# A change to a kernel

A Trainium2 kernel in raw Bass. Each change is traced through the code before it is run; then its result is given, and at the end why.

## The inputs

The reference program's inputs, by name, type and shape:

~~~text
L0_attn_x: float32 [4, 512, 256]
L0_attn_wq: float32 [256, 256]
L0_attn_bq: float32 [256]
L0_attn_wk: float32 [256, 256]
L0_attn_bk: float32 [256]
L0_attn_wv: float32 [256, 256]
L0_attn_bv: float32 [256]
L0_attn_wg: float32 [256, 256]
L0_attn_bg: float32 [256]
L0_attn_wo: float32 [256, 256]
L0_attn_bo: float32 [256]
L0_attn_gn_w: float32 [256]
L0_attn_gn_b: float32 [256]
L0_attn_gamma: float32 [16]
L0_ffn_gate_kernel: float32 [256, 8]
L0_ffn_w0_kernel: float32 [8, 256, 512]
L0_ffn_w1_kernel: float32 [8, 256, 512]
L0_ffn_wo_kernel: float32 [8, 512, 256]
L0_c: float32 [4, 256]
L0_wmod: float32 [256, 1536]
~~~

## The kernel

This version passes the check below. Parts that the changes do not touch are left out, as marked.

~~~python
from contextlib import ExitStack
import concourse.bass as bass
from concourse import mybir
F32 = mybir.dt.float32
I32 = mybir.dt.int32
U32 = mybir.dt.uint32
ALU = mybir.AluOpType
ACT = mybir.ActivationFunctionType
AX = mybir.AxisListType
P = 128
B, S, D = 4, 512, 256
H, DH = 16, 16
FT = D // P
HPT = H // FT
NC = S // P
NTOK = B * S
E, F = 8, 512
# ... lines 18 to 20 left out
COMB, TOK, BAT, ROW = D, D + E, D + E + 1, D + E + 2
# ... lines 22 to 24 left out
N_TILES = (NTOK * TOPK + E * (P - 1)) // P
EARLY = 10
# ... lines 27 to 33 stand in the diff
CREDIT = 2
class Ring:
    def __init__(self, items, banks, full, drained, later=()):
        self.names = [n for n, _ in items]
        self.who = [w for _, w in items]
        self.banks, self.full, self.drained, self.later = banks, full, drained, later
    def round(self, b, name):
        return b + 1 if name in self.later else b
    def bank(self, name):
        return self.banks[self.names.index(name) % 2]
    def filled(self, b, name):
        return self.round(b, name) * len(self.names) + (self.names.index(name) + 1)
    def drains(self, b, name):
        return self.count(self.round(b, name), self.names.index(name))
    def count(self, r, i):
        w = self.who[i]
        return self.drained[w], r * self.who.count(w) + (CREDIT + self.who[:i + 1].count(w))
    def free(self, b, name):
        i, r = self.names.index(name), self.round(b, name)
        if i >= 2:
            return self.count(r, i - 2)
        w = self.who[i - 2]
        return self.drained[w], r * self.who.count(w) + (CREDIT - (1 - i))
def adaln_block(nc, x, wq, bq, wk, bk, wv, bv, wg, bg, wo, bo, gn_w, gn_b, gamma,
                gate_k, w0, w1, wo_e, c, wmod, out):
    ctx = ExitStack()
    with ctx:
        def sb(name, shape, dt=F32):
            return ctx.enter_context(nc.sbuf_tensor(name, shape, dt))
        def sem(name):
            return ctx.enter_context(nc.semaphore(name))
# ... lines 65 to 69 left out
        wq_s, wk_s, wv_s, wg_s, wo_s = (sb(n, [P, FT, D]) for n in ("wq_s", "wk_s", "wv_s", "wg_s", "wo_s"))
# ... lines 71 to 76 left out
        bv_bc, bo_bc = sb("bv_bc", [P, D]), sb("bo_bc", [P, D])
        gam_bc = sb("gam_bc", [P, H])
        ident, tri, ones, blk, blkavg = (sb(n, [P, P]) for n in ("ident", "tri", "ones", "blk", "blkavg"))
# ... lines 80 to 91 left out
        st1, mv1 = sb("st1", [P, B * NC, 6]), sb("mv1", [P, B * NC, 2])
        ve1, rs1 = sb("ve1", [P, B * NC]), sb("rs1", [P, B * NC])
        xn = sb("xn", [P, NC, D])
        hT = sb("hT", [P, FT, S])
        qT, kT, qd = sb("qT", [P, FT, S]), sb("kT", [P, FT, S]), sb("qd", [P, FT, S])
        qx = sb("qx", [P, FT, HPT * P])
        vx = sb("vx", [P, NC, 2 * D])
# ... lines 99 to 108 left out
        st2, mv2, ve2, rs2 = sb("st2", [P, NC, 6]), sb("mv2", [P, NC, 2]), sb("ve2", [P, NC]), sb("rs2", [P, NC])
        h2 = sb("h2", [P, NC, ROW])
        h2T = hT
# ... lines 112 to 116 left out
        lg, mx, ix = sb("lg", [P, NC, E]), sb("mx", [P, NC, 8]), sb("ix", [P, NC, 8], U32)
# ... lines 118 to 140 left out
        ps = [ctx.enter_context(nc.psum_tensor(f"ps{i}", [P, 512], F32)) for i in range(8)]
# ... lines 142 to 146 left out
        front = Ring(FRONT, [ps[4], ps[5]], sem("front_full"), {"act": sem("front_act"), "dve": sem("front_dve")})
        tail = Ring(TAIL, [ps[6], ps[7]], sem("tail_full"), {"act": sem("tail_act"), "dve": sem("tail_dve")},
                    LATER)
# ... lines 150 to 161 left out
        scored, masked, pv_done, state_up = sems("scored masked pv_done state_up")
# ... lines 163 to 175 left out
        N_FRONT_CHAIN, N_TAIL_CHAIN = 4, 45
# ... lines 177 to 183 left out
        def run_steps(eng, step, first=0):
# ... lines 185 to 193 left out
            for i in range(EARLY + 4 * loops, N_TILES + 2):
                step(i, i)
        def table(i):
            return tabi[0] if isinstance(i, int) and i < EARLY else tabi[1]
        def heads(ap, pairs):
            base = [list(d) for d in ap.ap]
            return bass.AP(ap.tensor, ap.offset, [base[0], [4 * DH, pairs], [3 * DH, 2], [1, DH]])
        x_v = x.rearrange("b (t p) d -> b p t d", p=P)
        out_v = out[0:NTOK, :].rearrange("(b t p) d -> b p t d", p=P, t=NC)
        wk_v = lambda w: w.rearrange("(k p) n -> p k n", p=P)
        col = lambda v: v.rearrange("(k p) -> p k", p=P)
        wmod_v = wk_v(wmod)
        we_v = [(0, w0, FT, F), (FT * F, w1, FT, F), (2 * FT * F, wo_e, KF, D)]
        w0e = lambda e, k: we[:, e, k * F:(k + 1) * F]
        def h2T_bank(b, ft):
            return ps[7] if isinstance(b, int) and b == B - 1 else tail.bank(f"h2T{ft}")
        def wait(eng, pair):
            eng.wait_ge(pair[0], pair[1])
        def settle(eng, pairs, passed):
            for s, v in pairs:
                eng.wait_ge(s, v)
            eng.sem_inc(passed, 1)
# ... lines 216 to 287 left out
        def _(pool):
            g = nc.gpsimd
            for t, value in ((ident[:, :], 0.0), (tri[:, :], 1.0), (blk[:, :], 1.0), (hmask[:, :], 1.0),
                             (tmpl[:, :], 0.0)):
                last = g.memset(t, value)
# ... lines 293 to 318 left out
            def expand_q(b, c):
                if c == 0:
                    wait(pool, front.drains(b, "q0"))
                pool.wait_ge(scored, grp(b, 4 + 4 * (c - 1) + 2))
                q = qT[:, 0, c * P:(c + 1) * P].unsqueeze(1).broadcast_to([P, HPT, P])
                m = hmask[:, :].unsqueeze(2).broadcast_to([P, HPT, P])
                g.tensor_tensor(qx[:, 0, :].rearrange("p (h n) -> p h n", h=HPT), q, m, ALU.mult).then_inc(qx_pool, 1)
# ... lines 326 to 328 left out
            def modulate(b):
# ... lines 330 to 336 left out
                g.tensor_tensor(hv, hv, gsc[:, bass.ds(b, 1), D:2 * D].broadcast_to([P, NC, D]),
                                ALU.add).then_inc(h2_ready, 1)
            def scatter(b, tiles):
                if 0 in tiles:
                    settle(pool, [(idx_ready, b + 1), (row_ready, b + 1)], pool_passed)
                for t in tiles:
                    for k in range(TOPK):
                        g.indirect_dma_start(routed, bass.IndirectOffsetOnAxis(ap=idx[:, k, t:t + 1], axis=0),
                                             h2[:, t, :], None).then_inc(scattered, 16)
            def scatter_done(b):
                pool.wait_ge(scattered, 16 * (TOPK * NC) * b + 16 * (TOPK * NC))
                pool.sem_inc(h2_free, 1)
# ... lines 349 to 351 left out
            pool.sem_inc(h2_free, 1)
            pool.wait_ge(const_ready, CONSTS)
            expand_q(0, 0)
            pool.wait_ge(var1, 2)
            power(rs1[:, NC:B * NC], ve1[:, NC:B * NC], (B - 1) * NC, rstd1)
            for c in range(1, NC):
                expand_q(0, c)
            pool.wait_ge(gsc_in, 16)
            with pool.Fori(0, B - 1) as b:
                group_power(b)
                expand_q(b + 1, 0)
# ... lines 363 to 371 stand in the diff
                g.indirect_dma_start(gbr[s % 2], None, gb_dram, bass.IndirectOffsetOnAxis(
                    ap=meta[s % 4][:, BAT - D:BAT - D + 1].bitcast(I32), axis=0)).then_inc(gbr_in[s % 2], 16)
            def add_rows(i, s, first=False, last=False):
                if not last:
                    fetch_gb(i + 1, s + 1)
                if not first:
                    pool.wait_ge(added, 16 * i)
                    pool.sem_inc(added_ok, 1)
                settle(pool, [(y_done, i + 3)], pool_passed)
                g.indirect_dma_start(out, bass.IndirectOffsetOnAxis(
                    ap=meta[s % 4][:, TOK - D:TOK - D + 1].bitcast(I32), axis=0), ey[s % 2], None,
                    compute_op=ALU.add).then_inc(added, 16)
            pool.sem_inc(added_ok, 4)
# ... lines 385 to 403 left out
        def _(act):
# ... lines 405 to 416 left out
            def features(b):
                for ft in range(FT):
                    act.wait_ge(front.full, front.filled(b, f"hT{ft}"))
                    a.activation(hT[:, ft, :], front.bank(f"hT{ft}")[:, :], ACT.Identity,
                                 scale=ca1T[:, ft, bass.ds(b, 1)], bias=saT[:, ft, bass.ds(b, 1)])\
                        .then_inc(front.drained["act"], 1)
            def bias(b, n, dst, vec):
                for ft in range(FT):
                    act.wait_ge(front.full, front.filled(b, f"{n}{ft}"))
                    a.activation(dst[:, ft, :], front.bank(f"{n}{ft}")[:, :], ACT.Identity,
                                 bias=vec[:, ft:ft + 1]).then_inc(front.drained["act"], 1)
            def gate(b):
                for ft in range(FT):
                    act.wait_ge(front.full, front.filled(b, f"g{ft}"))
                    a.activation(z[:, ft, :], front.bank(f"g{ft}")[:, :], ACT.Identity,
                                 bias=bg_s[:, ft:ft + 1]).then_inc(z_ready, 1)
                    a.activation(th[:, ft, :], front.bank(f"g{ft}")[:, :], ACT.Tanh, scale=0.5,
                                 bias=bgh_s[:, ft:ft + 1]).then_inc(front.drained["act"], 1)
            def expand_q(b, c):
                if c == 0:
                    wait(act, front.drains(b, "q1"))
                act.wait_ge(scored, grp(b, 4 + 4 * (c - 1) + 4))
                for h in range(HPT):
                    a.activation(qx[:, 1, h * P:(h + 1) * P], qT[:, 1, c * P:(c + 1) * P], ACT.Copy,
                                 scale=hmask[:, h:h + 1]).then_inc(qx_act, 1)
# ... lines 442 to 444 left out
                    a.activation(ro[:, ft, :], ret[ft][:, :], ACT.Identity, scale=gA[:, ft:ft + 1],
                                 bias=gB[:, ft:ft + 1]).then_inc(ro_ready, 1)
            def h2_features(b):
                for ft in range(FT):
                    act.wait_ge(tail.full, tail.filled(b, f"h2T{ft}"))
                    a.copy(h2T[:, ft, :], h2T_bank(b, ft)[:, :]).then_inc(tail.drained["act"], 1)
            def top_tanh(b):
                act.wait_ge(vd_ready, b + 1)
                a.activation(vt[:, :], vd[:, :], ACT.Tanh, scale=0.5).then_inc(vt_ready, 1)
            act.sem_inc(tail.drained["act"], CREDIT + 2)
            act.sem_inc(front.drained["act"], CREDIT)
            act.sem_inc(ro_ready, 2)
# ... lines 457 to 461 left out
            act.wait_ge(bgh_ready, 1)
            gate(0)
# ... lines 464 to 471 stand in the diff
                group_normed(b)
                bias(b + 1, "k", kT, bk_s)
                gate(b + 1)
                expand_q(b + 1, 0)
# ... lines 476 to 483 stand in the diff
                act.wait_ge(it_full, i + 3)
                act.wait_ge(dn_full, i + 1)
                a.copy(eit[s % 2], ps[5][:, :].rearrange("p (k n) -> p k n", k=KF)).then_inc(it_act, 1)
# ... lines 487 to 490 left out
            def act_step(i, s):
                if not (isinstance(i, int) and not 0 <= i - 1 < N_TILES):
                    turn_back(i - 1, s - 1)
                if not (isinstance(i, int) and i >= N_TILES):
# ... lines 495 to 504 left out
        def _(dve):
            v = nc.vector
            class Chain:
# ... lines 508 to 511 left out
                def inc(self, ins):
                    ins.then_inc(self.s, 1)
                    self.k += 1
                def value(self):
                    return self.s, self.b * self.per + self.k
                def wait(self):
                    dve.wait_ge(*self.value())
# ... lines 519 to 521 left out
                def end(self):
                    assert self.k == self.per, (self.s, self.k)
            setup, ln1, fr, tl, tb = (Chain(setup_chain, 0), Chain(ln1_chain, 0), Chain(front_chain, N_FRONT_CHAIN),
# ... lines 525 to 554 left out
            def normed(b):
                for t in range(NC):
                    v.tensor_scalar(xn[:, t, :], tile_of_x(NC * b + t), mv1[:, bass.ds(NC * b + t, 1), 0],
                                    rs1[:, bass.ds(NC * b + t, 1)], ALU.subtract, ALU.mult).then_inc(xn_ready, 1)
# ... lines 559 to 576 left out
            v.tensor_copy(gve[:, :], ones[:, 0:FT]).then_inc(modrow_ready, 1)
# ... lines 578 to 595 left out
            dve.sem_inc(front.drained["dve"], CREDIT)
            dve.sem_inc(tail.drained["dve"], CREDIT)
            dve.sem_inc(masked, 2)
            dve.sem_inc(setup_done, 1)
            for b in range(1, B):
                dve.wait_ge(x_in[b], 16)
            norm_stats(ln1, NC, (B - 1) * NC, NC, st1, mv1, ve1, var1)
            def decay_q(b):
                for ft in range(FT):
                    wait(dve, front.drains(b, f"q{ft}"))
                    v.tensor_tensor(qd[:, ft, :].rearrange("p (c n) -> p c n", c=NC),
# ... lines 607 to 641 stand in the diff
                                    blk[:, :].unsqueeze(1).broadcast_to([P, FT, P]),
                                    ALU.mult).then_inc(tail.drained["dve"], 1)
                    if c:
                        wait(dve, tail.drains(b, n))
                        if c > 1:
                            dve.wait_ge(state_up, 4 * b + 2)
                        for ft in range(FT):
                            v.scalar_tensor_tensor(out=state[:, ft, :], in0=state[:, ft, :],
                                                   scalar=qdec[:, ft, P:P + 1], in1=stt[:, ft, :],
                                                   op0=ALU.mult, op1=ALU.add).then_inc(state_up, 1)
                for g in range(4):
                    n = 4 * c + g
                    dve.wait_ge(scored, grp(b, n) + (4 + 1))
                    dve.wait_ge(pv_done, grp(b, n) + 1)
# ... lines 656 to 663 stand in the diff
                for ft in range(FT):
                    tl.inc(v.bn_stats(gst[:, ft, :], ret[ft][:, :]))
                settle(dve, [tl.value()], dve_passed)
                tl.inc(v.bn_aggr(gmv[:, 0, :], gst[:, 0, :]))
                v.bn_aggr(gmv[:, 1, :], gst[:, 1, :]).then_inc(gn_stat, 1)
                dve.wait_ge(gn_full, b + 1)
                gb_ = tail.bank("gn")
# ... lines 671 to 673 left out
                dve.wait_ge(tail.full, tail.filled(b, "gn"))
                v.scalar_tensor_tensor(out=gve[:, :], in0=gb_[:, 8:8 + FT], scalar=EPS, in1=gav[:, :, 1],
                                       op0=ALU.add, op1=ALU.add).then_inc(tail.drained["dve"], 1)
# ... lines 677 to 689 left out
            def attention_out(b):
                for n, t0 in (("wo01", 0), ("wo23", 2)):
                    dve.wait_ge(tail.full, tail.filled(b, n))
                    att = tail.bank(n)[:, :].rearrange("p (t d) -> p t d", t=2)
                    tl.link(v.tensor_tensor(att, att, bo_bc[:, :].unsqueeze(1).broadcast_to([P, 2, D]), ALU.add))
                    tl.link(v.tensor_tensor(att, att, gsc[:, bass.ds(b, 1), 0:D].broadcast_to([P, 2, D]), ALU.mult))
                    xv = xs[:, bass.ds(NC * b + t0, 2), :]
                    v.tensor_tensor(xv, xv, att, ALU.add).then_inc(tail.drained["dve"], 1)
            def second_stats(b):
                settle(dve, [tail.drains(b, "wo23")], dve_passed)
                norm_stats(tl, NC * b, NC, 0, st2, mv2, ve2, var2)
            def second_norm(b):
                dve.wait_ge(rstd2, b + 1)
                dve.wait_ge(h2_free, b + 1)
# ... lines 704 to 710 stand in the diff
                settle(dve, [tail.drains(b, "logits")], dve_passed)
                for t in range(NC):
# ... lines 713 to 718 stand in the diff
                tl.link(v.tensor_copy(ixf[:, :, :], ix[:, :, 0:TOPK]))
                for k in range(TOPK):
                    tl.inc(v.tensor_tensor(oh[:, k, :, :], erow[:, :].unsqueeze(1).broadcast_to([P, NC, E]),
# ... lines 722 to 727 stand in the diff
                                     batid[:, bass.ds(NC * b, NC)]))
                dve.wait_ge(vt_ready, b + 1)
                for k, sg in ((0, 0.25), (1, -0.25)):
                    tl.inc(v.tensor_scalar(pk[:, k, :], vt[:, :], sg, 0.25, ALU.mult, ALU.add))
                tl.wait()
                for k in range(TOPK):
                    tl.inc(v.tensor_tensor(cmb[:, k, :, :], oh[:, k, :, :],
                                           pk[:, k, :].unsqueeze(2).broadcast_to([P, NC, E]), ALU.mult))
                tl.wait()
                v.tensor_tensor(h2[:, :, COMB:COMB + E], cmb[:, 0, :, :], cmb[:, 1, :, :],
                                ALU.add).then_inc(row_ready, 1)
            def places(b):
                dve.wait_ge(tail.full, tail.filled(b, "rank"))
                rk = tail.bank("rank")
                for t in range(NC):
                    tl.link(v.tensor_tensor(carry[:, t + 1, :], carry[:, t, :],
# ... lines 744 to 749 stand in the diff
                    tl.inc(v.tensor_tensor(posk[:, k, :, :], oh[:, k, :, :], pos[:, :, :], ALU.mult))
                tl.wait()
                tl.link(v.tensor_reduce(posf[:, :, :], posk[:, :, :, :], AX.X, ALU.add))
# ... lines 753 to 779 stand in the diff
                    tb.link(v.tensor_tensor(padr[:, :], carry[0:1, 0, :], ebase[0:1, :], ALU.add))
                    v.tensor_copy(padi[:, :], padr[:, :]).then_inc(pad_ready, 1)
                else:
                    tb.link(v.memset(done[:, :], 0.0))
                    v.tensor_scalar(base0[:, :], ecol[:, :], float(REGION), float(-PAD_ROW), ALU.mult, ALU.add)\
                        .then_inc(pad_early, 1)
            def tiles_before(rnd):
                dve.wait_ge(table_pe, 3 * rnd + 1)
                tb.link(v.tensor_scalar(cnti[:, :], table_ps[0:E, 0:1], float(P - 1) * rnd, None, ALU.add))
                tb.link(v.tensor_scalar(cnti[:, :], cnti[:, :], 7, None, ALU.logical_shift_right))
                tb.link(v.tensor_copy(tlf[:, :], cnti[:, :]))
                v.tensor_tensor(tls[:, :], tlf[:, :], done[:, :], ALU.subtract).then_inc(tls_ready, 1)
            def tile_columns(rnd):
                dve.wait_ge(table_pe, 3 * rnd + 2)
                dve.wait_ge(tls_ready, 2 * rnd + 1)
                tb.link(v.tensor_scalar(stc[:, :], table_ps[0:E, 1:2], float(EARLY * rnd), None, ALU.add))
                tb.inc(v.tensor_tensor(enc[:, :], stc[:, :], tls[:, :], ALU.add))
                tb.link(v.scalar_tensor_tensor(out=bas[:, :], in0=stc[:, :], scalar=float(-P), in1=base0[:, :],
                                               op0=ALU.mult, op1=ALU.add))
                tb.inc(v.tensor_scalar(ge, tile_f[:, :], stc[:, 0:1], None, ALU.is_ge))
                tb.link(v.scalar_tensor_tensor(out=bas[:, :], in0=done[:, :], scalar=float(P), in1=bas[:, :],
                                               op0=ALU.mult, op1=ALU.add))
                tb.inc(v.scalar_tensor_tensor(out=ine, in0=tile_f[:, :], scalar=enc[:, 0:1], in1=ge,
                                              op0=ALU.is_lt, op1=ALU.mult))
                tb.link(v.tensor_scalar(row0, tile_f[:, :], float(P), bas[:, 0:1], ALU.mult, ALU.add))
                if not rnd:
                    tb.link(v.tensor_scalar(done[:, :], stc[:, :], -1.0, float(EARLY), ALU.mult, ALU.add))
                    tb.link(v.scalar_tensor_tensor(out=done[:, :], in0=done[:, :], scalar=0.0, in1=tls[:, :],
                                                   op0=ALU.max, op1=ALU.min))
                tb.link(v.tensor_tensor(tab[:, 0, :], row0, ine, ALU.mult))
                v.tensor_scalar(tab[:, 1, :], ine, ecol[:, 0:1], None, ALU.mult).then_inc(tls_ready, 1)
            def table_rows(rnd):
                dve.wait_ge(table_pe, 3 * rnd + 3)
                if rnd:
                    tb.link(v.tensor_copy(tabi[1][:, :, 0:EARLY], tabi[0][:, :, 0:EARLY]))
                lo, hi = (EARLY, N_TILES) if rnd else (0, EARLY)
                v.tensor_scalar(tabi[rnd][:, 0, lo:hi], table_ps[0:1, 128 + lo:128 + hi], float(PAD_ROW), None,
                                ALU.add).then_inc(tab_ready, 1)
                v.tensor_copy(tabi[rnd][:, 1, lo:hi], table_ps[0:1, 128 + N_TILES + lo:128 + N_TILES + hi])\
                    .then_inc(tab_ready, 1)
                dve.wait_ge(tab_ready, 2 * rnd + 2)
# ... lines 821 to 825 left out
            def silu_mul(i, s):
                dve.wait_ge(th_done, i + 1)
                v.scalar_tensor_tensor(out=eth[s % 2], in0=eth[s % 2], scalar=1.0, in1=up_ps[s % 2][0][:, :],
                                       op0=ALU.add, op1=ALU.mult).then_inc(in_done, 1)
# ... lines 830 to 842 left out
            def dve_step(i, s):
                const = isinstance(i, int)
# ... lines 845 to 852 left out
            b = B - 1
            dve.sem_inc(row_used, 2)
# ... lines 855 to 863 stand in the diff
            silu_mul(0, 0)
            hidden(0, 0)
            attention_out(b)
            wait(dve, tail.drains(b, "wo23"))
            dve.sem_inc(tail.drained["dve"], 1)
            silu_mul(1, 1)
            take_rows(2, 2)
            second_stats(b)
            second_norm(b)
# ... lines 873 to 882 stand in the diff
                elif i == 6:
                    tile_columns(1)
                elif i == 7:
                    table_rows(1)
            run_steps(dve, dve_step, first=8)
        @block.tensor
        def _(pe):
            mm, tr = nc.tensor.matmul, nc.tensor.transpose
            pe.wait_ge(silu_ready, 1)
            pe.wait_ge(const_ready, CONSTS)
            for k in range(FT):
                last = tr(ps[4][:, k * B:(k + 1) * B], c_t[:, k * P:(k + 1) * P], ident[0:B, 0:B])
            last.then_inc(setup_pe, 1)
            pe.wait_ge(silu_ready, 2)
            pe.wait_ge(wmod_in, 16)
            for m in range(2 * FT):
                for k in range(FT):
                    last = mm(ps[5][:, m * B:(m + 1) * B], wmod_s[:, k, m * P:(m + 1) * P], siluT[:, k, :],
                              start=k == 0, stop=k == FT - 1)
            last.then_inc(setup_pe, 1)
            for m in range(2):
                for k in range(FT):
                    last = mm(ps[2 + m][0:B, :], siluT[:, k, :], wmod_s[:, k, 512 * (m + 1):512 * (m + 2)],
                              start=k == 0, stop=k == FT - 1)
            last.then_inc(setup_pe, 1)
            pe.sem_inc(scored, 4)
            pe.sem_inc(pv_done, 4)
            pe.wait_ge(modT_ready, 2)
            def turn_x(b):
                for ft in range(FT):
                    n = f"hT{ft}"
                    if ft == 0:
                        pe.wait_ge(xn_ready, NC * b + NC)
                    wait(pe, front.free(b, n))
                    for t in range(NC):
                        last = tr(front.bank(n)[:, t * P:(t + 1) * P], xn[:, t, ft * P:(ft + 1) * P], ident[:, :])
                    last.then_inc(front.full, 1)
            def project(b, w, s, tiles=range(FT)):
                for ft in tiles:
                    n = f"{w}{ft}"
                    wait(pe, front.free(b, n))
                    for k in range(FT):
# ... lines 925 to 938 stand in the diff
                    for c in range(m):
                        for ft in range(FT):
# ... lines 941 to 952 stand in the diff
                        if isinstance(b, int) and b == 0:
# ... lines 954 to 959 stand in the diff
                if c < NC - 1:
                    n = f"st{c}"
                    wait(pe, tail.free(b, n))
                    for ft in range(FT):
# ... lines 964 to 969 stand in the diff
                        pe.wait_ge(qx_pool, NC * b + (c + 1))
                    elif g == 2:
                        pe.wait_ge(qx_act, NC * HPT * b + HPT * (c + 1))
                    pe.wait_ge(masked, grp(b, n) + 1)
                    mm(sc[n % 2][:, :], kT[:, ft, cs], qx[:, ft, (g % 2) * 512:(g % 2 + 1) * 512],
                       start=True, stop=True).then_inc(scored, 1)
                if between is not None:
                    between()
                for g in range(4):
                    n, ft = 4 * c + g, g // 2
                    pe.wait_ge(masked, grp(b, n) + (1 + 2))
                    for i in range(4):
                        j, q = (4 * (g % 2) + i) // 2, i % 2
                        at = ft * D + j * 4 * DH + q * 2 * DH
                        last = mm(ret[ft][32 * j:32 * j + 32, cs], vx[:, c, at:at + 2 * DH],
                                  sm[:, g, i * P:(i + 1) * P], start=c == 0 and q == 0, stop=q == 1,
                                  skip_group_check=True)
                    last.then_inc(pv_done, 1)
            def average(b):
                pe.wait_ge(gn_stat, b + 1)
                wait(pe, tail.free(b, "gn"))
                mm(tail.bank("gn")[:, 0:2 * FT], blkavg[:, :], gmv[:, :, :].rearrange("p k m -> p (k m)"),
                   start=True, stop=True).then_inc(gn_full, 1)
            def average_dev(b):
                pe.wait_ge(gn_dev, b + 1)
                mm(tail.bank("gn")[:, 8:8 + FT], blkavg[:, :], gd2[:, :], start=True, stop=True)\
                    .then_inc(tail.full, 1)
            def out_rows(b):
                pe.wait_ge(prod_ready, 2 * b + 2)
                for n, t0 in (("wo01", 0), ("wo23", 2)):
                    wait(pe, tail.free(b, n))
                    for t in range(2):
                        for k in range(FT):
                            last = mm(tail.bank(n)[:, t * D:(t + 1) * D], ro[:, k, (t0 + t) * P:(t0 + t + 1) * P],
                                      wo_s[:, k, :], start=k == 0, stop=k == FT - 1)
                    last.then_inc(tail.full, 1)
            def turn_h2(b):
                pe.wait_ge(h2_ready, b + 1)
                for ft in range(FT):
                    n = f"h2T{ft}"
                    wait(pe, tail.free(b, n))
                    if isinstance(b, int) and b == B - 1 and ft:
                        wait(pe, tail.drains(b, "h2T0"))
                    for t in range(NC):
                        last = tr(h2T_bank(b, ft)[:, t * P:(t + 1) * P], h2[:, t, ft * P:(ft + 1) * P], ident[:, :])
                    last.then_inc(tail.full, 1)
            def router(b):
                wait(pe, tail.free(b, "logits"))
                wait(pe, tail.drains(b, "h2T1"))
                for t in range(NC):
                    for k in range(FT):
                        last = mm(tail.bank("logits")[:, t * E:(t + 1) * E], h2T[:, k, t * P:(t + 1) * P],
                                  gate_s[:, k, :], start=k == 0, stop=k == FT - 1)
                last.then_inc(tail.full, 1)
            def rank(b):
                wait(pe, tail.free(b, "rank"))
                pe.wait_ge(msk_ready, b + 1)
                mv = msk[:, :, :].rearrange("p t e -> p (t e)")
                mm(tail.bank("rank")[:, 0:NC * E], tri[:, :], mv, start=True, stop=True)
                mm(tail.bank("rank")[:, 64:64 + NC * E], ones[:, :], mv, start=True, stop=True).then_inc(tail.full, 1)
# ... lines 1030 to 1062 stand in the diff
                else:
                    pe.wait_ge(pad_early, 1)
                mm(table_ps[0:E, 0:1], carry[:, 0, :], ident[:, 0:1], start=True, stop=True).then_inc(table_pe, 1)
            def firsts(rnd):
                pe.wait_ge(tls_ready, 2 * rnd + 1)
                mm(table_ps[0:E, 1:2], tri[0:E, 0:E], tls[:, :], start=True, stop=True).then_inc(table_pe, 1)
            def fold(rnd):
                pe.wait_ge(tls_ready, 2 * rnd + 2)
                mm(table_ps[0:1, 128:128 + 2 * N_TILES], ones[0:E, 0:1], tab[:, :, :].rearrange("e a n -> e (a n)"),
# ... lines 1072 to 1074 left out
            def turn_rows(i, s):
# ... lines 1076 to 1078 left out
                for k in range(FT):
                    last = tr(ps[4][:, k * P:(k + 1) * P], rows[s % 2][:, k * P:(k + 1) * P], ident[:, :])
                last.then_inc(rt_full, 1)
            def up(i, s, e, which, done):
                for k in range(FT):
                    last = mm(up_ps[s % 2][which][:, :], rT[s % 2][:, k, :],
                              weights(e, (which * FT + k) * F, F), start=k == 0, stop=k == FT - 1)
                last.then_inc(done, 1)
            def turn_hidden(i, s):
                pe.wait_ge(in_done, 2 * i + 6)
                pe.wait_ge(it_act, i + 1)
                for k in range(KF):
                    last = tr(ps[5][:, k * P:(k + 1) * P], ein[s % 2][:, k * P:(k + 1) * P], ident[:, :])
                last.then_inc(it_full, 1)
            def down(i, s):
# ... lines 1094 to 1096 left out
                for k in range(KF):
                    last = mm(down_ps, eit[s % 2][:, k, :], weights(e, 2 * FT * F + k * D, D),
                              start=k == 0, stop=k == KF - 1)
                last.then_inc(dn_full, 1)
            def pe_step(i, s, between=None, before_down=None):
                const = isinstance(i, int)
                here = not (const and i >= N_TILES)
                before = not (const and not 0 <= i - 1 < N_TILES)
# ... lines 1105 to 1109 left out
                if between is not None:
                    between()
                if before:
# ... lines 1113 to 1117 left out
                if before_down is not None:
                    before_down()
                if before:
# ... lines 1121 to 1129 stand in the diff
            pe.sem_inc(dn_full, 2)
            average(b)
# ... lines 1132 to 1135 left out
            def out_drained():
                wait(pe, tail.drains(b, "wo23"))
                pe.sem_inc(tail.full, 1)
            pe_step(1, 1, before_down=out_drained)
            pe_step(2, 2)
            turn_h2(b)
            pe_step(3, 3, between=lambda: router(b))
            def last_rank():
                wait(pe, tail.drains(b, "logits"))
                pe.sem_inc(tail.full, 1)
                rank(b)
            pe_step(4, 4, between=last_rank)
            pe_step(5, 5, between=lambda: counts(1))
            pe_step(6, 6, between=lambda: firsts(1))
            pe_step(7, 7, between=lambda: fold(1))
# ... lines 1151 to 1169 left out
~~~

## The check

Each version is built for the chip and then run in the instruction-level simulator with its race detector on. The run must end, and the outputs must be finite and agree with the reference within bounds. A version can fail by a data race, a semaphore race, a deadlock, NaN or inf, wrong values, a read of memory that it has not written, or a refusal by the build. The simulator fills memory that was never written with NaN and refuses most reads of bytes that still belong to an earlier tile.

## Change 1, to the kernel above

~~~diff
--- before.py
+++ after.py
@@ -27,7 +27,7 @@
 assert EARLY <= ((B - 1) * S * TOPK - E * (P - 1)) // P
 WE = FT * F * 2 + KF * D
 FRONT = [("hT0", "act"), ("hT1", "act"), ("q0", "act"), ("q1", "act"), ("k0", "act"), ("k1", "act"),
-         ("g0", "act"), ("g1", "act"), ("v01", "dve"), ("v23", "dve"), ("kd01", "dve"), ("kd2", "dve")]
+         ("kd01", "dve"), ("kd2", "dve"), ("g0", "act"), ("g1", "act"), ("v01", "dve"), ("v23", "dve")]
 TAIL = [("st0", "dve"), ("h2T0", "act"), ("h2T1", "act"), ("logits", "dve"), ("st1", "dve"), ("rank", "dve"),
         ("st2", "dve"), ("gn", "dve"), ("wo01", "dve"), ("wo23", "dve")]
 LATER = ("h2T0", "h2T1", "logits", "rank")
@@ -363,9 +363,8 @@
                 modulate(b)
                 expand_q(b + 1, 1)
                 expand_q(b + 1, 2)
-                scatter(b, (0,))
                 expand_q(b + 1, 3)
-                scatter(b, (1, 2, 3))
+                scatter(b, range(NC))
                 scatter_done(b)
             def fetch_gb(i, s):
                 settle(pool, [(row_used, i + 3), (y_done, i + 1)], pool_passed)
@@ -464,8 +463,8 @@
             act.wait_ge(const_ready, CONSTS)
             expand_q(0, 0)
             expand_q(0, 1)
+            expand_q(0, 2)
             with act.Fori(0, B - 1) as b:
-                expand_q(b, 2)
                 expand_q(b, 3)
                 features(b + 1)
                 bias(b + 1, "q", qT, bq_s)
@@ -476,8 +475,8 @@
                 expand_q(b + 1, 1)
                 h2_features(b)
                 top_tanh(b)
+                expand_q(b + 1, 2)
             b = B - 1
-            expand_q(b, 2)
             expand_q(b, 3)
             act.sem_inc(it_act, 1)
             def turn_back(i, s):
@@ -607,35 +606,37 @@
                                     qT[:, ft, :].rearrange("p (c n) -> p c n", c=NC),
                                     qdec[:, ft, 0:P].unsqueeze(1).broadcast_to([P, NC, P]),
                                     ALU.mult).then_inc(qd_ready, 1)
-            def gates_and_rows(b):
+            def gates(b):
                 fr.start(b)
                 for ft in range(FT):
                     wait(dve, front.drains(b, f"g{ft}"))
                     zv = z[:, ft, :]
                     fr.inc(v.scalar_tensor_tensor(out=zv, in0=th[:, ft, :], scalar=1.0, in1=zv,
                                                   op0=ALU.add, op1=ALU.mult))
-                for n, t0 in (("v01", 0), ("v23", 2)):
-                    dve.wait_ge(front.full, front.filled(b, n))
-                    for t in range(2):
-                        ins = v.tensor_tensor(heads(vx[:, t0 + t, :], H // 2),
-                                              front.bank(n)[:, t * D:(t + 1) * D].rearrange("p (j q d) -> p j q d", q=2, d=DH),
-                                              bv_bc[:, :].rearrange("p (j q d) -> p j q d", q=2, d=DH), ALU.add)
-                        if t:
-                            ins.then_inc(front.drained["dve"], 1)
-                        else:
-                            fr.inc(ins)
+            def rows_v(b, n, t0):
+                dve.wait_ge(front.full, front.filled(b, n))
+                for t in range(2):
+                    ins = v.tensor_tensor(heads(vx[:, t0 + t, :], H // 2),
+                                          front.bank(n)[:, t * D:(t + 1) * D].rearrange("p (j q d) -> p j q d", q=2, d=DH),
+                                          bv_bc[:, :].rearrange("p (j q d) -> p j q d", q=2, d=DH), ALU.add)
+                    if t:
+                        ins.then_inc(front.drained["dve"], 1)
+                    else:
+                        fr.inc(ins)
+            def rows_k(b):
                 for n, c0, m in (("kd01", 0, 2), ("kd2", 2, 1)):
                     dve.wait_ge(front.full, front.filled(b, n))
                     v.tensor_tensor(kd[:, c0:c0 + m, :].rearrange("p c (h d) -> p c h d", d=DH),
                                     front.bank(n)[:, 0:m * D].rearrange("p (c h d) -> p c h d", c=m, d=DH),
                                     kdec[:, :].unsqueeze(1).unsqueeze(3).broadcast_to([P, m, H, DH]),
                                     ALU.mult).then_inc(front.drained["dve"], 1)
-                fr.end()
-            def chunk_dve(b, c, between=None):
+            def chunk_dve(b, c, between={}):
                 if c < NC - 1:
                     n = f"st{c}"
                     dve.wait_ge(tail.full, tail.filled(b, n))
                     if c == 1 and isinstance(b, int) and b == 0:
+                        dve.sem_inc(tail.drained["dve"], 1)
+                    if c == 2 and isinstance(b, int) and b == 0:
                         dve.sem_inc(tail.drained["dve"], 1)
                     dst = stt if c else state
                     v.tensor_tensor(dst[:, :, :], tail.bank(n)[:, 0:D].rearrange("p (k n) -> p k n", k=FT),
@@ -656,8 +657,8 @@
                     v.tensor_tensor(sm[:, g, :], sc[n % 2][:, :],
                                     dmask[:, 4 * g:4 * g + 4, :].rearrange("p h n -> p (h n)"),
                                     ALU.mult).then_inc(masked, 1)
-                    if g == 1 and between is not None:
-                        between()
+                    for step in between.get(g, ()):
+                        step()
             def group_norm(b, between=None):
                 tl.start(b)
                 settle(dve, [(pv_done, grp(b, 4 * NC) + 4)], dve_passed)
@@ -704,7 +705,7 @@
                 for t in range(NC):
                     v.tensor_scalar(h2[:, t, 0:D], tile_of_x(NC * b + t), mv2[:, t, 0:1], rs2[:, t:t + 1],
                                     ALU.subtract, ALU.mult).then_inc(h2n_ready, 1)
-            def choose(b):
+            def choose_top(b):
                 dve.wait_ge(tail.full, tail.filled(b, "logits"))
                 v.tensor_copy(lg[:, :, :], tail.bank("logits")[:, 0:NC * E].rearrange("p (t e) -> p t e", e=E))\
                     .then_inc(tail.drained["dve"], 1)
@@ -713,6 +714,7 @@
                     tl.inc(v.max(mx[:, t, :], lg[:, t, :]))
                 tl.wait()
                 v.tensor_tensor(vd[:, :], mx[:, :, 0], mx[:, :, 1], ALU.subtract).then_inc(vd_ready, 1)
+            def choose_places(b):
                 for t in range(NC):
                     tl.inc(v.max_index(ix[:, t, :], mx[:, t, :], lg[:, t, :]))
                 tl.wait()
@@ -722,6 +724,7 @@
                                            ixf[:, :, k:k + 1].broadcast_to([P, NC, E]), ALU.is_equal))
                 tl.wait()
                 v.tensor_tensor(msk[:, :, :], oh[:, 0, :, :], oh[:, 1, :, :], ALU.add).then_inc(msk_ready, 1)
+            def choose_weights(b):
                 tl.inc(v.tensor_copy(h2[:, :, TOK:TOK + 1].rearrange("p t a -> p (t a)").bitcast(I32),
                                      tokid[:, bass.ds(NC * b, NC)]))
                 tl.inc(v.tensor_copy(h2[:, :, BAT:BAT + 1].rearrange("p t a -> p (t a)").bitcast(I32),
@@ -744,6 +747,7 @@
                                             rk[:, 64 + E * t:64 + E * t + E], ALU.add))
                 v.tensor_tensor(pos[:, :, :], rk[:, 0:NC * E].rearrange("p (t e) -> p t e", e=E),
                                 carry[:, 0:NC, :], ALU.add).then_inc(tail.drained["dve"], 1)
+            def rows_of_tokens(b):
                 wait(dve, tail.drains(b, "rank"))
                 tl.link(v.tensor_tensor(pos[:, :, :], pos[:, :, :], ebase[:, :].unsqueeze(1).broadcast_to([P, NC, E]), ALU.add))
                 for k in range(TOPK):
@@ -753,27 +757,43 @@
                 v.tensor_copy(idx[:, :, :], posf[:, :, :]).then_inc(idx_ready, 1)
                 tl.link(v.tensor_copy(carry[:, 0, :], carry[:, NC, :]))
                 tl.end()
+            def normed_next(b):
+                dve.wait_ge(state_up, 4 * (b - 1) + 4)
+                normed(b)
+            def chunks_0_to_2(b, before=None):
+                if before is None:
+                    for c in range(3):
+                        chunk_dve(b, c)
+                    return
+                chunk_dve(b, 0)
+                chunk_dve(b, 1, {1: [lambda: choose_top(before)],
+                                 3: [lambda: choose_places(before)]})
+                chunk_dve(b, 2, {0: [lambda: places(before)], 2: [lambda: choose_weights(before)],
+                                 3: [lambda: rows_of_tokens(before)]})
             decay_q(0)
-            gates_and_rows(0)
-            chunk_dve(0, 0)
-            chunk_dve(0, 1)
-            dve.sem_inc(tail.drained["dve"], 1)
+            rows_k(0)
+            gates(0)
+            rows_v(0, "v01", 0)
+            rows_v(0, "v23", 2)
+            fr.end()
+            chunks_0_to_2(0)
             dve.wait_ge(rstd1, 2)
             dve.wait_ge(gsc_in, 16)
             with dve.Fori(0, B - 1) as b:
-                chunk_dve(b, 2)
-                chunk_dve(b, 3, between=lambda: normed(b + 1))
+                normed_next(b + 1)
+                chunk_dve(b, 3)
                 group_norm(b)
                 decay_q(b + 1)
                 gated(b)
                 attention_out(b)
+                rows_k(b + 1)
                 second_stats(b)
-                gates_and_rows(b + 1)
+                gates(b + 1)
+                rows_v(b + 1, "v01", 0)
                 second_norm(b)
-                chunk_dve(b + 1, 0)
-                choose(b)
-                chunk_dve(b + 1, 1)
-                places(b)
+                rows_v(b + 1, "v23", 2)
+                fr.end()
+                chunks_0_to_2(b + 1, b)
             tb.start(0)
             def tiles_of_experts(rnd):
                 if rnd:
@@ -855,9 +875,8 @@
             dve.sem_inc(in_done, 4)
             dve.sem_inc(y_done, 2)
             tiles_of_experts(0)
-            chunk_dve(b, 2, between=lambda: tiles_before(0))
-            tile_columns(0)
-            chunk_dve(b, 3, between=lambda: table_rows(0))
+            chunk_dve(b, 3, {0: [lambda: tiles_before(0)], 2: [lambda: tile_columns(0)]})
+            table_rows(0)
             group_norm(b, between=lambda: take_rows(0, 0))
             take_rows(1, 1)
             gated(b)
@@ -873,10 +892,13 @@
             for i in range(2, 8):
                 dve_step(i, i)
                 if i == 3:
-                    choose(b)
+                    choose_top(b)
+                    choose_places(b)
+                    choose_weights(b)
                     dve.sem_inc(tail.drained["dve"], 1)
                 elif i == 4:
                     places(b)
+                    rows_of_tokens(b)
                     tiles_of_experts(1)
                 elif i == 5:
                     tiles_before(1)
@@ -925,14 +947,7 @@
                         last = mm(front.bank(n)[:, :], s[:, k, ft * P:(ft + 1) * P], hT[:, k, :],
                                   start=k == 0, stop=k == FT - 1)
                     last.then_inc(front.full, 1)
-            def rows_v_k(b):
-                for n, t0 in (("v01", 0), ("v23", 2)):
-                    wait(pe, front.free(b, n))
-                    for t in range(2):
-                        for k in range(FT):
-                            last = mm(front.bank(n)[:, t * D:(t + 1) * D], hT[:, k, (t0 + t) * P:(t0 + t + 1) * P],
-                                      wv_s[:, k, :], start=k == 0, stop=k == FT - 1)
-                    last.then_inc(front.full, 1)
+            def rows_k(b):
                 wait(pe, front.drains(b, "k1"))
                 for n, c0, m in (("kd01", 0, 2), ("kd2", 2, 1)):
                     wait(pe, front.free(b, n))
@@ -941,12 +956,20 @@
                             last = tr(front.bank(n)[:, c * D + ft * P:c * D + (ft + 1) * P],
                                       kT[:, ft, (c0 + c) * P:(c0 + c + 1) * P], ident[:, :])
                     last.then_inc(front.full, 1)
-            def chunk_pe(b, c, between=None):
+            def rows_v(b):
+                for n, t0 in (("v01", 0), ("v23", 2)):
+                    wait(pe, front.free(b, n))
+                    for t in range(2):
+                        for k in range(FT):
+                            last = mm(front.bank(n)[:, t * D:(t + 1) * D], hT[:, k, (t0 + t) * P:(t0 + t + 1) * P],
+                                      wv_s[:, k, :], start=k == 0, stop=k == FT - 1)
+                    last.then_inc(front.full, 1)
+            def chunk_pe(b, c, between=None, before_scores=None):
                 cs = slice(c * P, (c + 1) * P)
                 if c == 0:
                     pe.wait_ge(ro_ready, 2 * b + 2)
                     pe.wait_ge(qd_ready, 2 * b + 2)
-                    wait(pe, front.drains(b, "kd2"))
+                    wait(pe, front.drains(b, "v01"))
                 else:
                     if c == 1:
                         wait(pe, tail.drains(b, "st0"))
@@ -954,6 +977,10 @@
                             pe.sem_inc(tail.full, 3)
                     else:
                         pe.wait_ge(state_up, 4 * b + 2 * (c - 1))
+                    if c == 2:
+                        wait(pe, front.drains(b, "v23"))
+                        if isinstance(b, int) and b == 0:
+                            pe.sem_inc(tail.full, 1)
                     for ft in range(FT):
                         mm(ret[ft][:, cs], state[:, ft, :], qd[:, ft, cs], start=True, stop=False,
                            skip_group_check=True)
@@ -964,6 +991,8 @@
                         last = mm(tail.bank(n)[:, ft * P:(ft + 1) * P], kd[:, c, ft * P:(ft + 1) * P],
                                   heads(vx[:, c, ft * D:(ft + 1) * D], HPT // 2), start=True, stop=True)
                     last.then_inc(tail.full, 1)
+                if before_scores is not None:
+                    before_scores()
                 for g in range(4):
                     n, ft = 4 * c + g, g // 2
                     if g == 0:
@@ -1030,33 +1059,32 @@
             turn_x(0)
             wait(pe, front.drains(0, "hT1"))
             pe.wait_ge(w_in, 16 * 4)
-            for w, s in (("q", wq_s), ("k", wk_s), ("g", wg_s)):
-                project(0, w, s)
-            rows_v_k(0)
+            project(0, "q", wq_s)
+            project(0, "k", wk_s)
+            rows_k(0)
+            project(0, "g", wg_s)
+            rows_v(0)
             pe.wait_ge(setup_done, 1)
-            chunk_pe(0, 0)
-            chunk_pe(0, 1)
-            wait(pe, tail.drains(0, "st1"))
-            pe.sem_inc(tail.full, 1)
+            for c in range(3):
+                chunk_pe(0, c)
             pe.wait_ge(wo_in, 16 * 2)
             with pe.Fori(0, B - 1) as b:
-                chunk_pe(b, 2)
-                chunk_pe(b, 3)
-                turn_x(b + 1)
+                chunk_pe(b, 3, between=lambda: turn_x(b + 1))
+                wait(pe, front.drains(b + 1, "hT1"))
+                project(b + 1, "q", wq_s, [0])
                 average(b)
-                wait(pe, front.drains(b + 1, "hT1"))
-                project(b + 1, "q", wq_s)
+                project(b + 1, "q", wq_s, [1])
                 average_dev(b)
-                project(b + 1, "k", wk_s, [0])
+                project(b + 1, "k", wk_s)
                 out_rows(b)
-                project(b + 1, "k", wk_s, [1])
+                rows_k(b + 1)
                 project(b + 1, "g", wg_s)
-                rows_v_k(b + 1)
+                rows_v(b + 1)
                 chunk_pe(b + 1, 0)
                 turn_h2(b)
                 router(b)
                 chunk_pe(b + 1, 1)
-                rank(b)
+                chunk_pe(b + 1, 2, before_scores=lambda: rank(b))
             def counts(rnd):
                 if rnd:
                     pe.wait_ge(pad_ready, 1)
@@ -1121,9 +1149,8 @@
                     down(i - 1, s - 1)
             b = B - 1
             counts(0)
-            chunk_pe(b, 2, between=lambda: firsts(0))
+            chunk_pe(b, 3, between=lambda: firsts(0))
             fold(0)
-            chunk_pe(b, 3)
             pe.wait_ge(tab_ready, 2)
             pe.wait_ge(we_in, 16 * 3 * E)
             pe.sem_inc(it_full, 2)
~~~

### Trace

1. Hunks in order.
   - FRONT: `kd01`, `kd2` move ahead of `g0`, `g1`, `v01`, `v23`. TAIL and LATER stand unchanged in context.
   - Pool: one scatter call after `expand_q(b + 1, 3)`.
   - ACT: `expand_q(.., 2)` moves to the end of the preceding trip.
   - DVE: `gates_and_rows` becomes `gates`, `rows_v`, `rows_k`. `chunk_dve` takes a dict of steps per g, and a second b == 0 credit is given at c == 2.
   - DVE: `choose` and `places` are split. `normed_next` and `chunks_0_to_2` are new, and the loop and the last batch are reordered.
   - PE: `rows_k` and `rows_v` are split. `chunk_pe` waits on `v01`, then on `v23` at c == 2, and gets `before_scores`. `turn_x` sits inside chunk 3, `rank` inside chunk 2, and `firsts`/`fold` around chunk 3.

2. Front ring counts. Indices are hT0 0, hT1 1, q0 2, q1 3, k0 4, k1 5, kd01 6, kd2 7, g0 8, g1 9, v01 10, v23 11. PE fills in that order in both prologue and loop. DVE drains kd01, kd2, v01, v23, the ring's DVE order. With CREDIT 2, round 0 gives 3, 4, 5, 6. `free(1, "hT0")` is 4 + (2 - 1) = 5, the drain of v01 in round 0, and hT1 needs 6. `free(b, "g0")` is the drain of kd01. All agree.

3. Does chunk 0 read kd or vx too early? PE waits for `front.drains(b, "v01")`, 5 in round 0. On DVE that increment follows both kd writes and both v01 writes, and the Trainium skill gives VectorE a strict FIFO queue. Chunks 0 and 1 need vx columns 0 and 1, both from v01. Chunk 2 adds the v23 wait. The first read of each is covered.

4. `fr` chain: `gates` gives two increments, and each `rows_v` one (its t = 0). That is 4, equal to `N_FRONT_CHAIN`. `rows_k` uses no `fr`, so calling it before `fr.start` is harmless.

5. Overwrites in the loop. `rows_v(b+1)` writes vx after `group_norm(b)`, which settles `(pv_done, grp(b, 4 * NC) + 4)`. `rows_k(b+1)` writes kd after chunk 2's state products, which DVE already waited for through `tail.full`. hT (also h2T) is rewritten by `features(b+1)` only after `front.full` from `turn_x(b+1)`, which PE issues after `router(b-1)` and `rows_v(b)`. The skill says matmuls complete in program order.

6. Does `turn_x` inside chunk 3 lock up? It needs `xn_ready`, which DVE supplies in `normed_next(b + 1)` ahead of `chunk_dve(b, 3)`. That step waits for `state_up` >= 4b + 4, and chunks 1 and 2 give 2 + 2 per batch. It is satisfied.

7. PE from `project q` to `rows_v`, b = 0. q1 is filled after `average(b)`, which DVE feeds from `group_norm`. ACT drains q1 and then runs `group_normed`. Both k projections need only q drains. `out_rows` needs `gated`, which needs ACT's `group_normed`. `rows_k` on PE needs the k1 drain, which follows on ACT. g0 needs DVE's kd01 drain, after `attention_out`. No cycle appears.

8. Tail ring, DVE members: st0 1st, logits 2nd, st1 3rd, rank 4th, st2 5th, gn 6th, wo01 7th, wo23 8th; eight per round. So `drains` in round r is 8r + 2 + position. Round 0, with credit 2: st0 gives 3; the c == 1 `sem_inc` gives 4; st1 gives 5 (wait: 5). The c == 2 `sem_inc` gives 6; st2 gives 7 (wait: 7). gn, wo01 and wo23 bring 8, 9, 10. The round 0 counts hold in the prologue and the first trip. `tail.full` likewise: 1, then +3 = 4, st1 5, +1 = 6, st2 7, then 10 by wo23.

9. Round 1 begins at `chunks_0_to_2(b + 1, b)` with b = 0. `chunk_dve(1, 0)` drains st0: 11, as `drains(1, "st0")` asks. No `choose` now stands between chunks 0 and 1. `chunk_dve(1, 1, {1: [choose_top], ...})` starts next, and the dict is consulted only after the mask of g == 1.

10. What does the head of that chunk need? It waits for `tail.full` >= 10 + 5 = 15. PE has filled st0 (11), h2T0, h2T1 (13), logits (14), then st1 in `chunk_pe(b + 1, 1)`. `free(st1)` is the ACT drain of h2T1, which ACT gives in `h2_features(b)`, so 15 arrives. DVE multiplies into `stt`, and `.then_inc(tail.drained["dve"], 1)` raises it from 11 to 12.

11. Then `if c: wait(dve, tail.drains(b, n))`. `drains(1, "st1")` is count(1, 4) = 8 + 2 + 3 = 13. The missing increment is the one for logits, in `choose_top`: `v.tensor_copy(lg...).then_inc(tail.drained["dve"], 1)`. It lies later in the same DVE stream, behind this wait. Can anything else supply it? The c == 1 `sem_inc` requires an integer b equal to 0, and here b + 1 is a loop expression. Every other printed increment of this semaphore is a DVE instruction further on. DVE stops at 12 against 13.

12. Could an unseen surplus save it? Parts of `group_norm` are left out, but the eight printed drains already match the ring's eight per round, so nothing printed gives a surplus.

13. The other engines then stop. ACT waits in `top_tanh(b)` for `vd_ready`, which `choose_top` would give. PE's chunk 1 scores need `masked`, and its state matmuls are followed by waits on DVE.

14. Chunk 2 has the same shape. DVE drains st2 (8r + 6 without rank) and waits for 8r + 7, while `places` comes only after g == 0. PE also fills st2 before `rank`, against the ring's order rank 5, st2 6. This comes later than step 11.

15. Weighing. The prologue and the first trip up to `chunk_dve(1, 0)` look ordered, with no earlier race found. The stop in step 11 holds on every schedule, since the wait and its only remaining supplier share one in-order queue. The forecast is a deadlock on VectorE in the first loop trip, at the st1 drain wait of batch 1.

Verdict before the run: it deadlocks (chance of passing: 4 in 100).

### Result

The version deadlocked.

~~~text
DeadlockException: Deadlock detected!
simulate(): machine quiescent with 13 timeline(s) still parked — deadlock:
  Core 0: DVE waits for an instruction of its own.
  The program has branches, so an instruction said to be still to come may never run.
  Core 0: DVE is stuck at I-1765 (TensorScalarPtr, kernel.py:650): tail_dve (Sem105) is 12 and must be >= 13. DVE I-1577 (TensorScalarPtr, kernel.py:676) adds 1 on each pass of its loop, and DVE is stuck in that loop at I-1765; 14 more instructions would add to it.
  Core 0: PL is stuck at I-607 (TensorTensor, kernel.py:325): scored (Sem143) is 26 and must be >= 30. PE I-2789 (Matmult, kernel.py:1003) adds 1 on each pass of its loop, and PE is stuck in that loop at I-3044; 19 more instructions would add to it.
  Core 0: SP is stuck at I-4681 (FusedRegOps, just before kernel.py:254): tail_dve (Sem105) is 12 and must be >= 18. DVE I-1577 (TensorScalarPtr, kernel.py:676) adds 1 on each pass of its loop, and DVE is stuck in that loo
~~~

## Trying a fix

Step 11 found it: `tail_dve` (Sem105) is 12, must be >= 13, at kernel.py:650; SP's 18 is downstream, its line cut. Step 14 names the twin at st2. Keeping TAIL and its banks, the repair drains logits before st1, and fills and drains rank before st2.

~~~diff
--- before.py
+++ after.py
@@ -766,8 +766,8 @@
                         chunk_dve(b, c)
                     return
-                chunk_dve(b, 0)
-                chunk_dve(b, 1, {1: [lambda: choose_top(before)],
-                                 3: [lambda: choose_places(before)]})
-                chunk_dve(b, 2, {0: [lambda: places(before)], 2: [lambda: choose_weights(before)],
+                chunk_dve(b, 0, {3: [lambda: choose_top(before)]})
+                chunk_dve(b, 1, {1: [lambda: choose_places(before)],
+                                 3: [lambda: places(before)]})
+                chunk_dve(b, 2, {2: [lambda: choose_weights(before)],
                                  3: [lambda: rows_of_tokens(before)]})
             decay_q(0)
@@ -985,4 +985,6 @@
                         mm(ret[ft][:, cs], state[:, ft, :], qd[:, ft, cs], start=True, stop=False,
                            skip_group_check=True)
+                if before_scores is not None:
+                    before_scores()
                 if c < NC - 1:
                     n = f"st{c}"
@@ -992,6 +994,4 @@
                                   heads(vx[:, c, ft * D:(ft + 1) * D], HPT // 2), start=True, stop=True)
                     last.then_inc(tail.full, 1)
-                if before_scores is not None:
-                    before_scores()
                 for g in range(4):
                     n, ft = 4 * c + g, g // 2
~~~

Both sides now follow TAIL: st0, logits, st1, rank, st2 drain at 11 to 15 in round 1, and the first-round credits already fit that order. `places` waits for a rank that PE issues after chunk 1, whose masks are all given by then; `msk_ready` comes at g == 1. The last batch keeps its banks. The remaining risk is a race in left-out lines or in the reordered last batch, which the deadlock hid. Chance of passing: 80 in 100.

The patched version passed the check.

The run confirms that chunks 1 and 2 now complete in every loop trip without a race; the patched version was not run on a chip. The patch cures the fault: the logits and rank drains now come before the waits that count them. All of `choose_top` now precedes chunk 1, where only the logits copy had to. The rank hunks were not tested alone.

## Why change 1 failed

A wait for a count can be met only if enough increments to reach that count can come without it. The ring's arithmetic in `count` numbers the DVE drains in TAIL order, and the Trainium skill's PSUM page gives VectorE a strict FIFO queue, so a drain behind the wait in the same stream cannot help.

Before the change, `choose(b)` stood between chunks 0 and 1 and protected the st1 wait. `places(b)` and `rank(b)` followed chunk 1 and came before chunk 2 in the next trip or after the loop, which protected st2.

A chip run was not made, but the wait can never be met there either.

The trace in hindsight. The forecast was right, and step 11 decided it. Step 12 rested on left-out parts of `group_norm`; the count that the run printed settles that no surplus exists. Step 10's claim that 15 arrives is settled too, since DVE got past the st1 multiply. Step 14 named a second fault: 8r + 6 reached against 8r + 7 asked, so 14 against 15 in round 1. It was not run by itself, as DVE stopped before it. The patched version does not have it, because rank is now filled and drained before st2: rank gives 14 and st2 gives 15.

To carry over. When a drain that shares a counted semaphore is moved, or a wait on it, check that enough increments to reach each wait's count can come without that wait: those that its own engine issues earlier, and those of other engines that do not depend on it. Compare the drain order with the ring's list too, since a count reached by another drain does not show that the named one has come.
